# Two convolution stages, each followed by a top-two routed expert layer

A Trainium2 kernel in raw Bass, and a series of changes to it. Each change is traced through the code, then its result is given.

The kernel runs in phases: a normalised 7-tap convolution, a router that places tokens in expert regions, an expert phase over `BLOCKS` = 152 blocks of 128 rows, and then a second convolution, routing and expert pass. In `conv0_phase` the sync engine streams `CIN` = 26 weight slices through a ring of `WRING` = 4, the scalar and vector engines split weights and pixels into high and low parts, and the tensor engine sums their products in four PSUM accumulators. In the expert pipeline each block is loaded into one of eight `xg` slots, transposed, split, multiplied, activated, transposed again, multiplied and scattered out. Its PSUM tensors `ps_x`, `ps_h`, `ps_ht` and `ps_y` come in pairs chosen by the parity of the block. Every engine has its own instruction stream, and semaphore counts, one per block or slice, order writers against readers.

## The inputs

The reference program's inputs, by name, type and shape:

~~~text
x: float32 [16, 128, 24, 24]
L0_conv_codebook: float32 [1024]
L0_conv_bias: float32 [128]
L0_ffn_Wg: float32 [128, 8]
L0_ffn_W1: float32 [8, 128, 512]
L0_ffn_W2: float32 [8, 512, 128]
L1_conv_bias: float32 [128]
L1_conv_up_filter: float32 [12]
L1_conv_down_filter: float32 [12]
L1_ffn_router_w: float32 [128, 8]
L1_ffn_w1: float32 [8, 128, 256]
L1_ffn_w2: float32 [8, 256, 128]
L1_ffn_w3: float32 [8, 128, 256]
~~~

## The kernel

This version passes the check below. Parts that the changes do not touch are left out, as marked.

~~~python
from contextlib import ExitStack, contextmanager
import numpy as np
import concourse.bass as bass
from concourse import mybir
F32 = mybir.dt.float32
F32R = mybir.dt.float32r
BF16 = mybir.dt.bfloat16
I32 = mybir.dt.int32
U32 = mybir.dt.uint32
ALU = mybir.AluOpType
ACT = mybir.ActivationFunctionType
AX = mybir.AxisListType
P = 128
IMAGES, SIDE = 16, 24
PIXELS = SIDE * SIDE
TOKENS = IMAGES * PIXELS
TILES = TOKENS // P
EXPERTS = 8
FF = 512
BLOCKS = 2 * TILES + EXPERTS
TABLE = BLOCKS + 8
REGION = TOKENS + P
SPARE = TABLE - 2 * TILES
PAY = 132
DEST, WEIGHT = P, P + 1
NORM_STEPS, PICK_STEPS, PLACE_STEPS = 3, 5, 4
CGS, CIN = 5, 26
CP = CGS * SIDE
LAST_CIN = P - CIN * (CGS - 1)
LAST_P = (CGS - 1) * SIDE
TAPS, HALO = 7, 3
WPAD = SIDE + 2 * HALO
NW = SIDE * IMAGES
KLEN = TAPS * CP
WRING, NRING = 4, 3
ROWS = 5
TPX = ROWS * SIDE
QT = 5
IG = 4
IMAGE_GROUPS = IMAGES // IG
GROUPS = IMAGE_GROUPS * QT
NC = IG * P
CHOICES = 2 * IG
ANSWERS = GROUPS * TPX * CHOICES
FIR = 12
UP = 58
PAIRS = UP // 2
PPX = 2 * UP
N_UP = 2 * ROWS + 4
N_DOWN = 2 * ROWS
GAIN = float(np.sqrt(2.0))
@contextmanager
def stage_semaphores(nc, prefix):
    taken = []
    def named(name):
        taken.append(nc.alloc_semaphore(name=prefix + name))
# ... lines 57 to 60 left out
def pixels(q):
    return (ROWS if q < QT - 1 else SIDE - ROWS * (QT - 1)) * SIDE
def tile_of(dram, ig, q):
    v = dram.rearrange("(n p) c -> p n c", p=PIXELS)
    return v[q * TPX:q * TPX + pixels(q), bass.ds(ig * IG, IG), :]
# ... lines 66 to 71 left out
def last_user(n, ring, turn):
    return n - ring if n >= ring else max(m for m in range(turn) if m % ring == n) - turn
def groups(eng, step, between=None):
    for q in range(QT):
# ... lines 76 to 78 left out
    with eng.Fori(1, IMAGE_GROUPS) as ig:
        for q in range(QT):
            step(ig, q)
def before(ig, q):
    if q:
        return ig, q - 1
    return None if isinstance(ig, int) and ig == 0 else (ig - 1, QT - 1)
class Chain:
    def __init__(self, eng, sem, base=0):
        self.eng, self.sem, self.base, self.n = eng, sem, base, 0
# ... lines 89 to 92 left out
def conv0_phase(nc, io, r, xs, x):
    with ExitStack() as ctx:
        sb = lambda n, s, d=F32: ctx.enter_context(nc.sbuf_tensor(n, s, d))
        sem = ctx.enter_context(stage_semaphores(nc, ""))
        cen = sb("c0_cen", [P, NW, CIN])
        part, rstd = sb("c0_part", [P, NW]), sb("c0_rstd", [P, NW])
        wring = sb("c0_w", [P, WRING, KLEN])
        wh, wl = sb("c0_wh", [P, 2, KLEN], F32R), sb("c0_wl", [P, 2, KLEN], F32R)
        nrm = sb("c0_nrm", [P, NRING, IMAGE_GROUPS, WPAD, IG])
        ph, pl = sb("c0_ph", [P, 2, IMAGE_GROUPS, WPAD, IG], F32R), sb("c0_pl", [P, 2, IMAGE_GROUPS, WPAD, IG], F32R)
        bias, check, osign = sb("c0_bias", [P, CIN]), sb("c0_check", [P, NW]), sb("c0_osign", [P, 2])
        mean_w, before_f = sb("c0_meanw", [P, CP]), sb("before_f", [P, P])
        sq = r.x[:].rearrange("p g t c -> p (g t c)")[:, 0:NW * CIN].rearrange("p (n c) -> p n c", c=CIN)
        ps_stat = [ctx.enter_context(nc.psum_tensor(f"c0_ps{i}", [P, 512], F32)) for i in range(4)]
        ps = [ctx.enter_context(nc.psum_tensor(f"c0_acc{i}", [P, 512], F32)) for i in range(4)]
        mean_w_in, consts_in, route_consts, blank_in = sem("c0_mean_w_in"), sem("c0_consts_in"), sem("c0_route_consts"), sem("c0_blank_in")
        x_in = [sem(f"c0_x_in{i}") for i in range(4)]
        w_in = [sem(f"c0_w_in{i}") for i in range(WRING)]
        (cleared, ones_set, summed, mean_ready, centred, squared, var_summed, var_ready, var_eps, std_ready, inverted, rstd_ready,
         before_ready) = (sem("c0_" + n) for n in ("cleared", "ones", "summed", "mean", "centred", "squared", "var_summed", "var",
                                                   "var_eps", "std", "inverted", "rstd", "before"))
        wh_ready, w_free, normed, ph_ready, split_ready, acc_ready, scaled, acc_free = (
            sem("c0_" + n) for n in ("wh", "w_free", "normed", "ph", "split", "acc", "scaled", "acc_free"))
        Q = NW // 4
        quarter = lambda q: slice(q * Q, (q + 1) * Q)
        block = ctx.enter_context(nc.Block())
        @block.sync
        def _(sp):
            for q in range(4):
                sp.dma_start(x[0:CP, quarter(q), :], io["xh"][:, quarter(q), :]).then_inc(x_in[q], 16)
            for i in range(CIN):
                if i >= WRING:
                    sp.wait_ge(w_free, i - WRING + 1)
                sp.dma_start(wring[0:CP, i % WRING, :], io["w0"][i]).then_inc(w_in[i % WRING], 16)
            sp.wait_ge(route_consts, 16 * 9)
            sp.wait_ge(blank_in, 16)
        @block.gpsimd
        def _(pool):
            nc.gpsimd.memset(sq[LAST_P:CP, :, LAST_CIN:CIN], 0.0).then_inc(cleared, 1)
            pool.wait_ge(cleared, 1)
            nc.gpsimd.memset(nrm[:, :, :, 0:HALO, :].rearrange("p s g w t -> p (s g) w t"), 0.0).then_inc(cleared, 1)
            nc.gpsimd.memset(nrm[:, :, :, HALO + SIDE:, :].rearrange("p s g w t -> p (s g) w t"), 0.0).then_inc(cleared, 1)
            nc.gpsimd.memset(r.ones[:], 1.0).then_inc(ones_set, 1)
            pool.wait_ge(cleared, 3)
            pool.wait_ge(ones_set, 1)
            pool.wait_ge(rstd_ready, 1)
            for i in range(CIN):
                if i >= NRING:
                    pool.wait_ge(split_ready, i - NRING + 1)
                nc.gpsimd.tensor_tensor(nrm[0:CP, i % NRING, :, HALO:HALO + SIDE, :].rearrange("p g w t -> p g (w t)"),
                                        cen[0:CP, :, i].rearrange("p (g n) -> p g n", g=IMAGE_GROUPS),
                                        rstd[0:CP, :].rearrange("p (g n) -> p g n", g=IMAGE_GROUPS), ALU.mult).then_inc(normed, 1)
        @block.scalar
        def _(act):
            act.dma_start(mean_w[0:CP], io["mean_w"]).then_inc(mean_w_in, 16)
            for dst, name in ((bias[0:CP], "bias0"), (check[0:CP], "check"), (osign[0:CP], "osign")):
                act.dma_start(dst, io[name]).then_inc(consts_in, 16)
            for dst, name in ((r.ident[:], "ident"), (before_f[:], "before"), (r.region[:], "region"),
                              (r.wg[:, 0, :], "wg0"), (r.wg[:, 1, :], "wg1"), (r.block_no[:], "block_no"), (r.dest[:], "dest")):
                act.dma_start(dst, io[name]).then_inc(route_consts, 16)
            act.dma_start(r.iota8[:].rearrange("p a e -> p (a e)"), io["iota8"]).then_inc(route_consts, 16)
            act.dma_start(r.blank[:].rearrange("p e c -> p (e c)"), io["blank"]).then_inc(route_consts, 16)
            act.dma_start(xs[EXPERTS * REGION:, :], io["blank_rows"]).then_inc(blank_in, 16)
            def square(q):
                act.wait_ge(centred, q + 1)
                nc.scalar.activation(sq[0:CP, quarter(q), 0:LAST_CIN], cen[0:CP, quarter(q), 0:LAST_CIN], ACT.Square)
                nc.scalar.activation(sq[0:LAST_P, quarter(q), LAST_CIN:CIN], cen[0:LAST_P, quarter(q), LAST_CIN:CIN], ACT.Square
                                     ).then_inc(squared, 1)
            def high_w(i):
                act.wait_ge(w_in[i % WRING], 16 * (i // WRING + 1))
                if i >= 2:
                    act.wait_ge(acc_ready, i - 1)
                nc.scalar.activation(wh[0:CP, i % 2], wring[0:CP, i % WRING], ACT.Copy).then_inc(wh_ready, 1)
            def high_x(i):
                act.wait_ge(normed, i + 1)
                nc.scalar.activation(ph[0:CP, i % 2], nrm[0:CP, i % NRING], ACT.Copy).then_inc(ph_ready, 1)
            def scale_out(i):
                act.wait_ge(acc_ready, i + 1)
                acc = ps[i % 4][0:CP, 0:NW].rearrange("p (a b t) -> p a b t", b=2, t=IG)
                for odd in range(2):
                    ins = nc.scalar.activation(acc[:, :, odd, :], acc[:, :, odd, :], ACT.Identity, bias=bias[0:CP, i:i + 1],
                                               scale=osign[0:CP, (i + odd) % 2:(i + odd) % 2 + 1])
                ins.then_inc(scaled, 1)
            for q in range(4):
                square(q)
            act.wait_ge(var_eps, 1)
            nc.scalar.activation(rstd[0:CP], rstd[0:CP], ACT.Sqrt).then_inc(std_ready, 1)
            for i in range(2):
                high_w(i)
            act.wait_ge(cleared, 3)
            high_x(0)
            act.wait_ge(consts_in, 48)
            for i in range(CIN):
                if i + 1 < CIN:
                    if i + 1 >= 2:
                        high_w(i + 1)
                    high_x(i + 1)
                if i:
                    scale_out(i - 1)
            scale_out(CIN - 1)
        @block.tensor
        def _(pe):
            pe.wait_ge(mean_w_in, 16)
            def mean(q):
                pe.wait_ge(summed, q + 1)
                nc.tensor.matmul(ps_stat[q][0:CP, 0:Q], mean_w[0:CP], part[0:CP, quarter(q)], start=True, stop=True
                                 ).then_inc(mean_ready, 1)
            def variance(q):
                pe.wait_ge(var_summed, q + 1)
                nc.tensor.matmul(ps_stat[q][0:CP, Q:2 * Q], mean_w[0:CP], part[0:CP, quarter(q)], start=True, stop=True
                                 ).then_inc(var_ready, 1)
            for q in range(4):
                mean(q)
                if q >= 2:
                    variance(q - 2)
            variance(2)
            variance(3)
            for i in range(CIN):
                h = i % 2
                pe.wait_ge(split_ready, i + 1)
                if i >= 4:
                    pe.wait_ge(acc_free, i - 3)
                parts = ((wh, ph), (wl, ph), (wh, pl))
                for n in range(3 * TAPS):
                    kw, (w, v) = n // 3, parts[n % 3]
                    ins = nc.tensor.matmul(ps[i % 4][0:CP, 0:NW], w[0:CP, h, kw * CP:(kw + 1) * CP], v[0:CP, h, :, kw:kw + SIDE, :].rearrange("p g w t -> p g (w t)"),
                                           start=n == 0, stop=n == 3 * TAPS - 1)
                ins.then_inc(acc_ready, 1)
        @block.vector
        def _(dve):
# ... lines 223 to 230 left out
            def sum_squares(q):
                if q == 0:
                    dve.wait_ge(cleared, 1)
                dve.wait_ge(squared, q + 1)
                nc.vector.tensor_reduce(part[0:CP, quarter(q)], sq[0:CP, quarter(q), :], AX.X, ALU.add).then_inc(var_summed, 1)
            def add_eps(q):
                dve.wait_ge(var_ready, q + 1)
                return nc.vector.tensor_scalar(rstd[0:CP, quarter(q)], ps_stat[q][0:CP, Q:2 * Q], 1e-6, None, ALU.add)
            def low_w(i):
                dve.wait_ge(wh_ready, i + 1)
                nc.vector.tensor_tensor(wl[0:CP, i % 2], wring[0:CP, i % WRING], wh[0:CP, i % 2].bitcast(F32), ALU.subtract
                                        ).then_inc(w_free, 1)
            def low_x(i):
                dve.wait_ge(ph_ready, i + 1)
                nc.vector.tensor_tensor(pl[0:CP, i % 2], nrm[0:CP, i % NRING], ph[0:CP, i % 2].bitcast(F32), ALU.subtract
                                        ).then_inc(split_ready, 1)
            def add_out(i):
                dve.wait_ge(scaled, i + 1)
                nc.vector.tensor_tensor(x[0:CP, :, i], ps[i % 4][0:CP, 0:NW], x[0:CP, :, i], ALU.add).then_inc(acc_free, 1)
            add_up(0)
            add_up(1)
            centre(0)
            add_up(2)
            centre(1)
            sum_squares(0)
            add_up(3)
            centre(2)
            sum_squares(1)
            centre(3)
            sum_squares(2)
            add_eps(0)
            add_eps(1)
            sum_squares(3)
            add_eps(2)
            add_eps(3).then_inc(var_eps, 1)
            dve.wait_ge(route_consts, 16 * 9)
            nc.vector.tensor_copy(r.before[:], before_f[:]).then_inc(before_ready, 1)
            dve.wait_ge(consts_in, 48)
            dve.wait_ge(std_ready, 1)
            nc.vector.reciprocal(rstd[0:CP], rstd[0:CP]).then_inc(inverted, 1)
            dve.wait_ge(inverted, 1)
            nc.vector.tensor_tensor(rstd[0:CP], rstd[0:CP], check[0:CP], ALU.mult).then_inc(rstd_ready, 1)
            low_w(0)
            low_w(1)
            low_x(0)
            for i in range(CIN):
                if i + 1 < CIN:
                    if i + 1 >= 2:
                        low_w(i + 1)
                    low_x(i + 1)
                if i:
                    add_out(i - 1)
            add_out(CIN - 1)
            dve.wait_ge(acc_free, CIN)
            dve.wait_ge(before_ready, 1)
class Routing:
    def __init__(self, nc, ctx):
        sb = lambda n, s, d=F32: ctx.enter_context(nc.sbuf_tensor(n, s, d))
        self.x = sb("x", [P, GROUPS, IG, P])
        self.ident = sb("ident", [P, P])
        self.before = sb("before", [P, P], BF16)
        self.ones = sb("ones", [P, P], BF16)
        self.blank = sb("blank", [P, EXPERTS, PAY])
        self.iota8 = sb("iota8", [P, CHOICES, EXPERTS])
        self.region = sb("region", [P, IG * EXPERTS])
        self.block_no = sb("block_no", [1, TABLE])
        self.dest = sb("dest", [P, GROUPS, CHOICES], I32)
        self.wg = sb("wg", [P, 2, EXPERTS])
        self.table = sb("table", [1, 2, TABLE], I32)
        self.gh = sb("gh", [P, N_UP * PPX], F32R)
        self.gl = sb("gl", [P, N_UP * PPX], F32R)
        self.down = sb("down", [P, N_DOWN * TPX])
class ExpertWeights:
    def __init__(self, nc, ctx, layer):
        sb = lambda n, d=F32: ctx.enter_context(nc.sbuf_tensor(f"{n}_{layer}", [P, EXPERTS * FF], d))
        self.w1h, self.w1l, self.w2 = sb("w1h", F32R), sb("w1l", F32R), sb("w2")
        self.w1f = self.w1l[:].bitcast(F32)
def weights_load(wt, eng, io, layer, w_in):
    k2 = FF // P if layer == 0 else FF // P // 2
    eng.dma_start(wt.w1f, io[f"w1_{layer}"].rearrange("p e f -> p (e f)")).then_inc(w_in, 16)
    eng.dma_start(wt.w2[:].rearrange("p (e k) -> p e k", e=EXPERTS)[:, :, 0:k2 * P],
                  io[f"w2_{layer}"].rearrange("p e c d -> p e (c d)")).then_inc(w_in, 16)
class Norm:
    def __init__(self, nc, ctx, sem, name, eps):
        sb = lambda n, s: ctx.enter_context(nc.sbuf_tensor(f"{name}_{n}", s, F32))
# ... lines 316 to 356 left out
class Router:
    def __init__(self, nc, ctx, sem, r, layer, xs, one_table=True):
        sb = lambda n, s, d=F32: ctx.enter_context(nc.sbuf_tensor(f"r{layer}_{n}", s, d))
        ps = lambda n: ctx.enter_context(nc.psum_tensor(f"r{layer}_ps_{n}", [P, 512], F32))
        self.nc, self.r, self.layer, self.xs = nc, r, layer, xs
        self.norm = Norm(nc, ctx, sem, f"ln{layer}", 1e-5)
        self.xn = sb("xn", [P, QT, 2, IG, PAY])
# ... lines 364 to 386 left out
def route_dest(ro, dve, ig, q):
# ... lines 388 to 391 left out
    ro.nc.vector.tensor_copy(
        ro.xn[0:px, q, :, :, DEST].bitcast(I32),
        ro.r.dest[0:px, bass.ds(QT * ig + q, 1), :].rearrange("p a (t k) -> p k (a t)", k=2))
def route_normalise(ro, dve, ig, q):
    px = pixels(q)
# ... lines 397 to 410 left out
def route_turn(ro, pe, ig, q):
# ... lines 412 to 414 left out
    for t in range(IG):
        ins = ro.nc.tensor.transpose(ro.ps_t[:, t * P:t * P + px], ro.xn[0:px, q, 0, t, 0:P], ro.r.ident[0:px, 0:px])
    ins.then_inc(ro.turned, 1)
def route_copy_turned(ro, act, ig, q):
# ... lines 419 to 423 left out
def route_logits(ro, pe, ig, q):
# ... lines 425 to 427 left out
    for t in range(IG):
        ins = ro.nc.tensor.matmul(ro.ps_l[0:px, t * EXPERTS:(t + 1) * EXPERTS], ro.xnt[:, t, 0:px],
                                    ro.r.wg[:, ro.layer, :], start=True, stop=True)
    ins.then_inc(ro.logits_ready, 1)
def route_pick(ro, dve, ig, q):
# ... lines 433 to 453 left out
def route_ranks(ro, pe, ig, q, tb=None):
# ... lines 455 to 464 left out
    nc.tensor.matmul(out(0), ro.r.ones[:, 0:px], ro.earlier[:].unsqueeze(1).to_broadcast([P, IG, EXPERTS]),
                     start=False, stop=True).then_inc(ro.rank_ready, 1)
def route_place(ro, dve, ig, q):
    nc, px, g = ro.nc, pixels(q), QT * ig + q
# ... lines 469 to 496 left out
def route_make_table(ro, dve):
# ... lines 498 to 500 left out
    ch.after(nc.vector.tensor_copy(ro.count[:], ro.ps_rank[:, 0:EXPERTS]))
    nc.vector.tensor_tensor(ro.tail_i[:], ro.count[0:1], r.region[0:1, 0:EXPERTS], ALU.add).then_inc(ro.tail_ready, 1)
    ch.after(nc.vector.tensor_scalar(ro.nblk_i[:], ro.count[:], float(P - 1), None, ALU.add))
    ch.after(nc.vector.tensor_scalar(ro.nblk_i[:], ro.nblk_i[:], 7, None, ALU.arith_shift_right))
# ... lines 505 to 527 left out
FIRST_REST = (IMAGE_GROUPS - 2, 1)
class Tables:
    PART = 64
    REST = TABLE - PART
    PACKED = PART - (EXPERTS - 1)
    TABLE_END = TABLE - PACKED
    def __init__(self, nc, ctx, sem, ro, r, room):
        sb = lambda n, s, d=F32: ctx.enter_context(nc.sbuf_tensor(f"tables_{n}", s, d))
# ... lines 536 to 547 left out
def tables_chain(tb, dve):
    ch = Chain(dve, tb.chain, tb.steps)
    return ch
# ... lines 551 to 605 left out
def tables_rest(tb, dve, step):
    nc, ro, r, ch = tb.nc, tb.ro, tb.r, tables_chain(tb, dve)
    if step == 0:
        need(dve, ro.counted, 1)
        ch.after(nc.vector.tensor_copy(ro.count[0:1], ro.ps_rank[0:1, 0:EXPERTS]))
        nc.vector.tensor_tensor(ro.tail_i[:], ro.count[0:1], r.region[0:1, 0:EXPERTS], ALU.add).then_inc(ro.tail_ready, 1)
        ch.after(nc.vector.tensor_scalar(tb.n_i[:], ro.count[0:1], float(P - 1), None, ALU.add))
        ch.after(nc.vector.tensor_scalar(tb.n_i[:], tb.n_i[:], 7, None, ALU.arith_shift_right))
# ... lines 614 to 626 left out
def route_store_tail(ro, sp, e):
    if e == 0:
        sp.wait_ge(ro.tail_ready, 1)
    end = sp.value_load(ro.tail_i[0:1, e:e + 1], min_val=0, max_val=EXPERTS * REGION - P)
    sp.dma_start(ro.xs[bass.ds(end, P), :], ro.r.blank[:, e, :]).then_inc(ro.tails, 16)
def route_finish(ro, pool):
    for q in range(QT):
        pool.wait_ge(ro.scattered[q], 16 * CHOICES * IMAGE_GROUPS)
def route0_phase(nc, io, r, wt, xs, c0_x, x1d):
    with ExitStack() as ctx:
        sem = ctx.enter_context(stage_semaphores(nc, "r0_"))
        ro = Router(nc, ctx, sem, r, 0, xs)
        fa, fb = (ctx.enter_context(nc.sbuf_tensor(n, [P, N_UP * PPX], F32)) for n in ("factor_a", "factor_b"))
        down_b = ctx.enter_context(nc.sbuf_tensor("down_b", [P, N_DOWN * TPX], F32))
# ... lines 641 to 647 left out
        LAST = (IMAGE_GROUPS - 1, QT - 1)
        @block.sync
        def _(sp):
            store_x(sp, 0)
            def load(ig, q):
                if q == 0:
                    sp.wait_ge(x_out[ig], 16)
                if ig:
                    sp.wait_ge(ro.norm.applied, QT * (ig - 1) + q + 1)
                for cg in range(CGS):
                    cw = CIN if cg < CGS - 1 else LAST_CIN
                    sp.dma_start(r.x[0:pixels(q), QT * ig + q, :, cg * CIN:cg * CIN + cw],
                                 x1d[ig, cg, ROWS * q:ROWS * q + pixels(q) // SIDE].rearrange("h w t c -> (h w) t c")[:, :, 0:cw]
                                 ).then_inc(x_in[q], 16)
            def load_weights():
                for dst, name in ((fa, "up_a"), (fb, "up_b"), (r.down, "down_a"), (down_b, "down_b")):
                    sp.dma_start(dst[:], io[name].rearrange("p m k -> p (m k)")).then_inc(factors_in, 16)
                weights_load(wt, sp, io, 0, w_in)
            for q in range(QT):
                load(0, q)
            load_weights()
            for ig in range(1, IMAGE_GROUPS):
                for q in range(QT):
                    load(ig, q)
            for e in range(EXPERTS):
                route_store_tail(ro, sp, e)
            sp.wait_ge(ro.tails, 16 * EXPERTS)
        @block.scalar
        def _(act):
            act.wait_ge(x_out[0], 16)
            for ig in range(1, IMAGE_GROUPS):
                store_x(act, ig)
            def step(ig, q):
                last = before(ig, q)
                norm_root(ro.norm, act, ig, q)
                if last:
                    route_exponent(ro, act, *last)
                route_copy_rows(ro, act, ig, q)
                route_copy_turned(ro, act, ig, q)
            groups(act, step)
            route_exponent(ro, act, *LAST)
            act.wait_ge(w_in, 32)
            nc.scalar.activation(wt.w1h[:], wt.w1f, ACT.Copy).then_inc(w_split, 1)
            act.wait_ge(g_ready, 1)
            nc.scalar.activation(r.gh[:], fa[:], ACT.Copy).then_inc(gh_ready, 1)
        @block.gpsimd
        def _(pool):
            route_clear(ro, pool)
            groups(pool, lambda ig, q: route_scatter(ro, pool, ig, q))
            route_finish(ro, pool)
        @block.tensor
        def _(pe):
            def step(ig, q):
                last = before(ig, q)
                if last:
                    route_ranks(ro, pe, *last)
                route_turn(ro, pe, ig, q)
                route_logits(ro, pe, ig, q)
            groups(pe, step)
            route_ranks(ro, pe, *LAST)
            route_count_all(ro, pe)
        @block.vector
        def _(dve):
            def step(ig, q):
                last = before(ig, q)
                need(dve, x_in[q], 16 * CGS * (ig + 1), ro.norm.beat)
                norm_measure(ro.norm, dve, ig, q, r.x[0:pixels(q), bass.ds(QT * ig + q, 1)].rearrange("p a t c -> p (a t) c"))
                if last:
                    route_pick(ro, dve, *last)
                norm_scale(ro.norm, dve, ig, q)
                route_normalise(ro, dve, ig, q)
                if last:
                    route_place(ro, dve, *last)
            groups(dve, step)
            route_pick(ro, dve, *LAST)
            dve.wait_ge(factors_in, 64)
            nc.vector.scalar_tensor_tensor(fa[:], fa[:], 4.0, fb[:], ALU.mult, ALU.mult).then_inc(g_ready, 1)
            route_place(ro, dve, *LAST)
            route_make_table(ro, dve)
            nc.vector.tensor_tensor(r.down[:], r.down[:], down_b[:], ALU.mult)
            dve.wait_ge(gh_ready, 1)
            nc.vector.tensor_tensor(r.gl[:], fa[:], r.gh[:].bitcast(F32), ALU.subtract)
            dve.wait_ge(w_split, 1)
            nc.vector.tensor_tensor(wt.w1l[:], wt.w1f, wt.w1h[:].bitcast(F32), ALU.subtract)
class Experts:
    U, AHEAD = 8, 7
    STEPS = BLOCKS // U
    def __init__(self, nc, sem, r, wt, layer, xs, ys, sbuf, psum, turn_b=None):
        self.nc, self.r, self.wt, self.layer, self.xs, self.ys, self.turn_b = nc, r, wt, layer, xs, ys, turn_b
        self.chunks = FF // P if layer == 0 else FF // P // 2
        self.hid = self.chunks * P
        self.xg, self.dest, self.weight, self.xh, self.xl, self.gate, self.h, self.ht, self.y = sbuf
        self.ps_x, self.ps_h, self.ps_ht, self.ps_y = psum
        self.x_in = [sem(f"x_in{s}") for s in range(self.U)]
        self.stored = [sem(f"stored{s}") for s in range(self.U)]
        (self.x_turned, self.x_split, self.h_ready, self.gated, self.hid_ready, self.h_turned, self.ht_ready, self.y_done,
         self.y_ready, self.hi_done, self.pool_beat) = (
            sem(n) for n in ("x_turned", "x_split", "h_ready", "gated", "hid_ready", "h_turned", "ht_ready", "y_done",
                             "y_ready", "hi_done", "pool_beat"))
    def written_out(self, step):
# ... lines 748 to 750 left out
    def steps(self, eng, step, second_part=None):
        for s in range(self.U):
            step(0, s, True)
        begin = 1
        if second_part is not None:
            with eng.Fori(1, self.turn_b) as it:
                for s in range(self.U):
                    step(it, s, False)
            second_part()
            begin = self.turn_b
        with eng.Fori(begin, self.STEPS) as it:
            for s in range(self.U):
                step(it, s, False)
def experts_load(ex, sp, second_part=None, besides=None):
    U, AHEAD = ex.U, ex.AHEAD
    row = lambda b: sp.value_load(ex.r.table[0:1, 0, bass.ds(b, 1)], min_val=0, max_val=EXPERTS * REGION + (SPARE - 1) * P)
    def load(b, slot, again):
        start = row(b)
        if again:
            sp.wait_ge(ex.x_split, b - U + 1)
        sp.dma_start(ex.xg[:, slot, :], ex.xs[bass.ds(start, P), :]).then_inc(ex.x_in[slot], 16)
    for s in range(AHEAD):
        load(s, s, False)
    def step(it, s, first):
        b = U * it + s
        load(b + AHEAD, (s + AHEAD) % U, not first or s + AHEAD >= U)
        if first and besides is not None:
            besides(s)
    ex.steps(sp, step, second_part)
    for s in range(U):
        sp.wait_ge(ex.x_in[s], 16 * (ex.STEPS + (1 if s < AHEAD else 0)))
def experts_scatter(ex, pool):
    U = ex.U
    def step(it, s, first):
        pool.wait_ge(ex.y_ready, U * it + s + 1)
        pool.sem_inc(ex.pool_beat, 1)
        ex.nc.gpsimd.indirect_dma_start(ex.ys, bass.IndirectOffsetOnAxis(ap=ex.dest[:, s:s + 1], axis=0),
                                        ex.y[:, s, :], None).then_inc(ex.stored[s], 16)
    ex.steps(pool, step)
    for s in range(U):
        pool.wait_ge(ex.stored[s], 16 * ex.STEPS)
def experts_multiply(ex, pe, second_part=None, room=None, before_steps=None):
    nc, U, wt, r, chunks = ex.nc, ex.U, ex.wt, ex.r, ex.chunks
    x_turned, x_split, h_ready, hid_ready, h_turned, ht_ready, y_done, y_ready = (
        ex.x_turned, ex.x_split, ex.h_ready, ex.hid_ready, ex.h_turned, ex.ht_ready, ex.y_done, ex.y_ready)
    def experts_from(b):
        return pe.value_load(r.table[0:1, 1, bass.ds(b, 1)], min_val=0, max_val=EXPERTS ** 8 - 1)
    def weights_of(experts, n):
        return ((experts >> (3 * n)) & (EXPERTS - 1)) * FF
    def turn_x(b, s, turn_no, early):
        if early and room is not None:
            room("x", s)
        pe.wait_ge(ex.x_in[s % U], 16 * (turn_no + 1))
        if not early:
            pe.wait_ge(x_split, b - 1)
        nc.tensor.transpose(ex.ps_x[s % 2][:, 0:P], ex.xg[:, s % U, 0:P], r.ident[:]).then_inc(x_turned, 1)
    def first_product(b, s, w, early):
        if early and room is not None:
            room("h", s)
        pe.wait_ge(x_split, b + 1)
        if not early:
            pe.wait_ge(hid_ready, b - 1)
        i = s % 2
        nc.tensor.matmul(ex.ps_h[i][:], ex.xl[:, i, :], wt.w1h[:, bass.ds(w, FF)], start=True, stop=False)
        nc.tensor.matmul(ex.ps_h[i][:], ex.xh[:, i, :], wt.w1l[:, bass.ds(w, FF)], start=False, stop=False)
        nc.tensor.matmul(ex.ps_h[i][:], ex.xh[:, i, :], wt.w1h[:, bass.ds(w, FF)], start=False, stop=True
                         ).then_inc(h_ready, 1)
    def turn_h(b, s, early):
        if early and room is not None:
            room("ht", s)
        pe.wait_ge(hid_ready, b + 1)
        if not early:
            pe.wait_ge(ht_ready, b - 1)
        for c in range(chunks):
            ins = nc.tensor.transpose(ex.ps_ht[s % 2][:, c * P:(c + 1) * P], ex.h[:, s % 2, c * P:(c + 1) * P], r.ident[:])
        ins.then_inc(h_turned, 1)
    def second_product(b, s, w, early):
        if early and room is not None:
            room("y", s)
        pe.wait_ge(ht_ready, b + 1)
        if not early:
            pe.wait_ge(y_ready, b - 1)
        for c in range(chunks):
            ins = nc.tensor.matmul(ex.ps_y[s % 2][:, 0:P], ex.ht[:, s % 2, c * P:(c + 1) * P],
                                   wt.w2[:, bass.ds(w + c * P, P)], start=c == 0, stop=c == chunks - 1)
        ins.then_inc(y_done, 1)
    held = pe.alloc_register(f"e{ex.layer}_experts")
    def hold_experts(b):
        pe.reg_load(held, r.table[0:1, 1, bass.ds(b, 1)])
    w = {}
    hold_experts(0)
    experts = pe.snap(held, min_val=0, max_val=EXPERTS ** 8 - 1)
    for s in range(2):
        w[s + 1] = weights_of(experts, s)
    for s in range(2):
        turn_x(s, s, 0, True)
    for s in range(2):
        first_product(s, s, w[s + 1], True)
    turn_x(2, 2, 0, False)
    if before_steps is not None:
        before_steps()
    def step(it, s, first):
        b = U * it + s
        turn_h(b, s, first and s < 2)
        turn_x(b + 3, s + 3, it + (1 if s + 3 >= U else 0), False)
        if s == 0:
            begin = 1 if first else 0
            experts = pe.snap(held, min_val=0, max_val=EXPERTS ** 8 - 1)
            for n in range(8):
                w[begin + n] = weights_of(experts, n)
        if not (first and s == 0):
            second_product(b - 1, s - 1, w[s], first and s < 3)
        first_product(b + 2, s + 2, w[s + 3], False)
        if s == 3:
            begin = 9 if first else 8
            experts = experts_from(8 if first else b + 4)
            for n in range(begin, U + 3):
                w[n] = weights_of(experts, n - begin)
        if s == U - 1:
            hold_experts(b)
    ex.steps(pe, step, second_part)
    second_product(BLOCKS - 1, U - 1, weights_of(pe.snap(held, min_val=0, max_val=EXPERTS ** 8 - 1), 0), False)
def experts_activate(ex, act):
    nc, U, layer = ex.nc, ex.U, ex.layer
    def activate(b, s, early):
        act.wait_ge(ex.h_ready, b + 1)
        i = s % 2
        if layer:
            if not early:
                act.wait_ge(ex.hid_ready, b - 1)
            nc.scalar.activation(ex.gate[:, i, :], ex.ps_h[i][:, 0:ex.hid], ACT.Silu).then_inc(ex.gated, 1)
        else:
            if not early:
                act.wait_ge(ex.h_turned, b - 1)
            nc.scalar.activation(ex.h[:, i, :], ex.ps_h[i][:], ACT.Silu).then_inc(ex.hid_ready, 1)
    def answer(b, s):
        act.wait_ge(ex.y_done, b + 1)
        nc.scalar.activation(ex.y[:, s % U, :], ex.ps_y[s % 2][:, 0:P], ACT.Copy,
                             scale=ex.weight[:, s % U:s % U + 1]).then_inc(ex.y_ready, 1)
    activate(0, 0, True)
    activate(1, 1, True)
    def step(it, s, first):
        b = U * it + s
        if not (first and s == 0):
            answer(b - 1, s - 1)
        activate(b + 2, s + 2, False)
    ex.written_out(step)
    answer(BLOCKS - 1, U - 1)
def experts_split(ex, dve, besides=None):
    nc, U, layer, hid = ex.nc, ex.U, ex.layer, ex.hid
    def split(b, s, turn_no, early):
        dve.wait_ge(ex.x_turned, b + 1)
        if not early:
            dve.wait_ge(ex.h_ready, b - 1)
        i, slot = s % 2, s % U
        if not isinstance(turn_no, int) or turn_no:
            dve.wait_ge(ex.stored[slot], 16 * turn_no)
        nc.vector.tensor_copy(ex.dest[:, slot:slot + 1], ex.xg[:, slot, DEST:DEST + 1].bitcast(I32))
        nc.vector.tensor_copy(ex.weight[:, slot:slot + 1], ex.xg[:, slot, WEIGHT:WEIGHT + 1])
        nc.vector.tensor_copy(ex.xh[:, i, :], ex.ps_x[i][:, 0:P]).then_inc(ex.hi_done, 1)
        dve.wait_ge(ex.hi_done, b + 1)
        nc.vector.tensor_tensor(ex.xl[:, i, :], ex.ps_x[i][:, 0:P], ex.xh[:, i, :].bitcast(F32), ALU.subtract
                                ).then_inc(ex.x_split, 1)
    def gate_product(b, s, early):
        dve.wait_ge(ex.gated, b + 1)
        if not early:
            dve.wait_ge(ex.h_turned, b - 1)
        i = s % 2
        nc.vector.tensor_tensor(ex.h[:, i, :], ex.gate[:, i, :], ex.ps_h[i][:, hid:2 * hid], ALU.mult
                                ).then_inc(ex.hid_ready, 1)
    split(0, 0, 0, True)
    split(1, 1, 0, True)
    split(2, 2, 0, False)
    if layer:
        gate_product(0, 0, True)
    def step(it, s, first):
        b = U * it + s
        dve.wait_ge(ex.h_turned, b + 1)
        if not (first and s < 2):
            dve.wait_ge(ex.y_done, b - 1)
        nc.vector.tensor_copy(ex.ht[:, s % 2, :], ex.ps_ht[s % 2][:, 0:hid]).then_inc(ex.ht_ready, 1)
        if layer:
            gate_product(b + 1, s + 1, first and s == 0)
        split(b + 3, s + 3, it + (s + 3) // U, False)
        if first and besides is not None:
            besides(s)
    ex.written_out(step)
    if layer:
        gate_product(BLOCKS + 1, U + 1, False)
def expert0_phase(nc, r, wt, xs, ys):
    with ExitStack() as ctx:
        sb = lambda n, s, d=F32: ctx.enter_context(nc.sbuf_tensor(f"e0_{n}", s, d))
        sem = ctx.enter_context(stage_semaphores(nc, "e0_"))
        ps = lambda n: [ctx.enter_context(nc.psum_tensor(f"e0_ps_{n}{i}", [P, 512], F32)) for i in range(2)]
        U = Experts.U
        sbuf = (sb("xg", [P, U, PAY]), sb("dest", [P, U], I32), sb("weight", [P, U]), sb("xh", [P, 2, P], F32R),
                sb("xl", [P, 2, P], F32R), None, sb("h", [P, 2, FF]), sb("ht", [P, 2, FF]), sb("y", [P, U, P]))
        ex = Experts(nc, sem, r, wt, 0, xs, ys, sbuf, (ps("x"), ps("h"), ps("ht"), ps("y")))
        block = ctx.enter_context(nc.Block())
        @block.sync
        def _(sp):
            experts_load(ex, sp)
        @block.gpsimd
        def _(pool):
            experts_scatter(ex, pool)
        @block.tensor
        def _(pe):
            experts_multiply(ex, pe)
        @block.scalar
        def _(act):
            experts_activate(ex, act)
        @block.vector
        def _(dve):
            experts_split(ex, dve)
class Answers:
    def __init__(self, nc, ctx, sem, r, ys, ring):
        self.nc, self.r, self.ring = nc, r, ring
        self.places = ys[0:ANSWERS].rearrange("(g p n) c -> p g (n c)", p=TPX, n=CHOICES)
        self.y = ctx.enter_context(nc.sbuf_tensor(f"answers_{ring}", [P, ring, IG, 2, P], F32))
# ... lines 970 to 976 left out
def answers_add(an, eng, vector, ig, q):
    px, s, g = pixels(q), q % an.ring, QT * ig + q
    per_turn = len(range(s, QT, an.ring))
    x = an.r.x[0:px, bass.ds(g, 1)].rearrange("p a t c -> p (a t) c")
    need(eng, an.y_in[s], 16 * (per_turn * ig + q // an.ring + 1), an.beat)
# ... lines 982 to 984 left out
def conv1_expert1_phase(nc, io, r, wt, xs, ys):
    with ExitStack() as ctx:
        sb = lambda n, s, d=F32: ctx.enter_context(nc.sbuf_tensor(f"c1_{n}", s, d))
# ... lines 988 to 990 left out
        R, ARING = 10, 3
        BATCHES = (PAIRS + 1) // 2
# ... lines 993 to 995 left out
        a, c = sb("a", [P, ARING, 2, NC]), sb("c", [P, R, NC])
        ro = Router(nc, ctx, sem, r, 1, xs, one_table=False)
        tb = Tables(nc, ctx, sem, ro, r, a[0:1].rearrange("p b t n -> p (b t n)"))
        ps_y = [ctx.enter_context(nc.psum_tensor(f"c1_py{i}", [P, 512], F32)) for i in range(2)]
        ps_z = [ctx.enter_context(nc.psum_tensor(f"c1_pz{i}", [P, 512], F32)) for i in range(3)]
# ... lines 1001 to 1004 left out
        AHEAD = 7
        LAG = 8
        up_w = lambda m: slice(m * PPX, (m + 1) * PPX)
        last_pair = lambda q: min(ROWS * q + 2 * ROWS - 1, PAIRS - 1)
        MEASURE, ROOT, SCALE, HIGH, SPLIT = ([ROWS * q - n for q in range(QT)] for n in (8, 6, 5, 4, 3))
        DOWN = [last_pair(q) + LAG for q in range(QT)]
        after = lambda n: [s + n for s in DOWN]
        U = Experts.U
# ... lines 1013 to 1024 left out
        ALL = IMAGE_GROUPS
# ... lines 1026 to 1045 left out
        def _(sp):
            sp.wait_ge(xf_clear, 1)
            for i in range(2):
                sp.dma_start(xf[TPX:TPX + 1, i], io["bias1"]).then_inc(bias_in, 16)
            for q in range(2):
                answers_load(an, sp, 0, q)
            weights_load(wt, sp, io, 1, w_in)
            for q in range(2, QT):
                answers_load(an, sp, 0, q)
            with sp.Fori(1, IMAGE_GROUPS) as ig:
                for q in range(QT):
                    answers_load(an, sp, ig, q)
            sp.wait_ge(tb.part_ready, 2)
            for q in range(QT):
                sp.wait_ge(ro.scattered[q], 16 * CHOICES * (FIRST_REST[0] + (1 if q < FIRST_REST[1] else 0)))
            sp.wait_ge(down_done, PAIRS * ALL)
            def tails(s):
                for e in ([], [0], [1], [2], [3], [4], [5], [6, 7])[s]:
                    route_store_tail(ro, sp, e)
            def second_part():
                sp.wait_ge(tb.rest_ready, 2)
                sp.wait_ge(ro.tails, 16 * EXPERTS)
                for q in range(QT):
                    sp.wait_ge(ro.scattered[q], 16 * CHOICES * ALL)
            experts_load(ex, sp, second_part, tails)
        @block.gpsimd
        def _(pool):
            nc.gpsimd.memset(xf[:], 0.0).then_inc(xf_clear, 1)
            def add(ig, q):
                if not isinstance(ig, int) or ig < IMAGE_GROUPS:
                    answers_add(an, pool, nc.gpsimd, ig, q)
            def turn(ig):
                for q in range(QT):
                    add(ig + (q + AHEAD) // QT, (q + AHEAD) % QT)
                    route_scatter(ro, pool, ig, q)
            for n in range(AHEAD):
                add(n // QT, n % QT)
            route_clear(ro, pool)
            turn(0)
            with pool.Fori(1, IMAGE_GROUPS - 2) as ig:
                turn(ig)
            turn(IMAGE_GROUPS - 2)
            turn(IMAGE_GROUPS - 1)
            experts_scatter(ex, pool)
# ... lines 1090 to 1133 left out
            def room(what, s):
                if what == "x" and s == 0 or what == "ht":
                    pe.wait_ge(z_added, QT * ALL)
                elif what == "x":
                    pe.wait_ge(ro.xnt_ready, QT * ALL)
                elif what == "h":
                    pe.wait_ge(y_copied, PAIRS * ALL)
                    pe.wait_ge(w_low, EXPERTS)
                elif s % 2 == 0:
                    pe.wait_ge(ro.picked_ready, QT * ALL)
                else:
                    pe.wait_ge(ro.tail_ready, 1)
# ... lines 1146 to 1206 left out
            def low_x(ig, q):
                px = pixels(q)
                need(dve, xh_ready, QT * ig + q + 1)
                nc.vector.tensor_tensor(xl[0:px, q], xf[0:px, q % 2], xh[0:px, q].bitcast(F32), ALU.subtract
                                        ).then_inc(xl_ready, 1)
# ... lines 1212 to 1266 left out
        def _(sp):
            groups(sp, lambda ig, q: answers_load(an, sp, ig, q))
        @block.vector
        def _(dve):
            groups(dve, lambda ig, q: answers_add(an, dve, nc.vector, ig, q))
        @block.scalar
        def _(act):
            def store(ig, q):
                need(act, an.added, QT * ig + q + 1)
                act.dma_start(tile_of(out, ig, q), r.x[0:pixels(q), bass.ds(QT * ig + q, 1)].rearrange("p a t c -> p (a t) c")
                              ).then_inc(stored, 16)
            groups(act, store)
            act.wait_ge(stored, 16 * GROUPS)
# ... lines 1280 to 1349 left out
def metaformer(nc, io, out):
    dram = lambda n, rows, cols: nc.dram_tensor(n, (rows, cols), F32).ap()
    x1 = nc.dram_tensor("x1", (IMAGE_GROUPS, CGS, SIDE, SIDE, IG, CIN), F32).ap()
    xs, ys = dram("routed", EXPERTS * REGION + SPARE * P, PAY), dram("answers", ANSWERS + (EXPERTS + SPARE) * P, P)
    with ExitStack() as ctx:
        r = Routing(nc, ctx)
        with ExitStack() as inner:
            x = inner.enter_context(nc.sbuf_tensor("c0_x", [P, NW, CIN], F32))
# ... lines 1358 to 1365 left out
def kernel(**inputs):
# ... lines 1367 to 1370 left out
    io = {k[3:]: nc.dram_tensor(k, v.shape, mybir.dt.from_np(v.dtype), kind="ExternalInput").ap() for k, v in arrays.items()}
    out = nc.dram_tensor("out", (TOKENS, P), F32, kind="ExternalOutput").ap()
# ... lines 1373 to 1376 left out
~~~

## The check

Each version is built for the chip and then run in the instruction-level simulator with its race detector on. The run must end, and the outputs must be finite and agree with the reference within bounds. A version can fail by a data race (a PSUM bank conflict among them), a semaphore race, a deadlock, NaN or inf, wrong values, a read of memory that it has not written, or a refusal by the build. The simulator fills memory that was never written with NaN and refuses most reads of bytes that still belong to an earlier tile.

## Change 1, to the kernel above

~~~diff
--- before.py
+++ after.py
@@ -808,8 +808,6 @@
         if early and room is not None:
             room("h", s)
         pe.wait_ge(x_split, b + 1)
-        if not early:
-            pe.wait_ge(hid_ready, b - 1)
         i = s % 2
         nc.tensor.matmul(ex.ps_h[i][:], ex.xl[:, i, :], wt.w1h[:, bass.ds(w, FF)], start=True, stop=False)
         nc.tensor.matmul(ex.ps_h[i][:], ex.xh[:, i, :], wt.w1l[:, bass.ds(w, FF)], start=False, stop=False)
~~~

The change removes the wait on `hid_ready` from `first_product`, which writes `ps_h[i]`, and leaves the wait on `x_split` there. Two things are to be checked: whether an earlier wait of the tensor engine on `hid_ready` covers block `b - 2` at each `first_product(b)` that is not early, and whether `hid_ready` counts the last read of `ps_h[i]` in both layers.

`first_product` with `early` false is called only from `step`, as `first_product(b + 2, s + 2, w[s + 3], False)`. For that block the removed line asked for `hid_ready` at `(b + 2) - 1`, which is `b + 1`. The same `step` opens with `turn_h(b, s, first and s < 2)`, whose unconditional `pe.wait_ge(hid_ready, b + 1)` stands earlier in the tensor engine's one stream. In step 0, block 2 needs count 1 and `turn_h` of block 0 has waited for 1. Both calls sit in one body, so every loop turn keeps this order, and the same count is still waited for.

`ps_h[i]` alternates between two tensors, so block `b + 2` overwrites block `b`. In layer 0 the Silu activation from `ex.ps_h[i][:]` into `ex.h` is the only reader, and it increments `hid_ready`. In layer 1 the activation reads `0:ex.hid` and increments `gated`; `gate_product` waits for `gated` at `b + 1`, reads `hid:2 * hid` and then increments `hid_ready`. Count `b + 1` therefore follows the last read of block `b` in both layers, before the `start=True` matmul.

Verdict: it passes the check.

Result: the version passed the check.

## Change 2, to the kernel above

~~~diff
--- before.py
+++ after.py
@@ -118,12 +118,23 @@
         block = ctx.enter_context(nc.Block())
         @block.sync
         def _(sp):
+            later = ((r.ident[:], "ident"), (before_f[:], "before"), (r.region[:], "region"), (r.wg[:, 0, :], "wg0"),
+                     (r.wg[:, 1, :], "wg1"), (r.block_no[:], "block_no"), (r.dest[:], "dest"),
+                     (r.iota8[:].rearrange("p a e -> p (a e)"), "iota8"), (r.blank[:].rearrange("p e c -> p (e c)"), "blank"))
+            def later_constant(n):
+                if n < len(later):
+                    dst, name = later[n]
+                    sp.dma_start(dst, io[name]).then_inc(route_consts, 16)
+                elif n == len(later):
+                    sp.dma_start(xs[EXPERTS * REGION:, :], io["blank_rows"]).then_inc(blank_in, 16)
             for q in range(4):
                 sp.dma_start(x[0:CP, quarter(q), :], io["xh"][:, quarter(q), :]).then_inc(x_in[q], 16)
             for i in range(CIN):
                 if i >= WRING:
                     sp.wait_ge(w_free, i - WRING + 1)
                 sp.dma_start(wring[0:CP, i % WRING, :], io["w0"][i]).then_inc(w_in[i % WRING], 16)
+                if i >= 2 * WRING:
+                    later_constant(i - 2 * WRING)
             sp.wait_ge(route_consts, 16 * 9)
             sp.wait_ge(blank_in, 16)
         @block.gpsimd
@@ -147,12 +158,6 @@
             act.dma_start(mean_w[0:CP], io["mean_w"]).then_inc(mean_w_in, 16)
             for dst, name in ((bias[0:CP], "bias0"), (check[0:CP], "check"), (osign[0:CP], "osign")):
                 act.dma_start(dst, io[name]).then_inc(consts_in, 16)
-            for dst, name in ((r.ident[:], "ident"), (before_f[:], "before"), (r.region[:], "region"),
-                              (r.wg[:, 0, :], "wg0"), (r.wg[:, 1, :], "wg1"), (r.block_no[:], "block_no"), (r.dest[:], "dest")):
-                act.dma_start(dst, io[name]).then_inc(route_consts, 16)
-            act.dma_start(r.iota8[:].rearrange("p a e -> p (a e)"), io["iota8"]).then_inc(route_consts, 16)
-            act.dma_start(r.blank[:].rearrange("p e c -> p (e c)"), io["blank"]).then_inc(route_consts, 16)
-            act.dma_start(xs[EXPERTS * REGION:, :], io["blank_rows"]).then_inc(blank_in, 16)
             def square(q):
                 act.wait_ge(centred, q + 1)
                 nc.scalar.activation(sq[0:CP, quarter(q), 0:LAST_CIN], cen[0:CP, quarter(q), 0:LAST_CIN], ACT.Square)
@@ -280,6 +285,8 @@
                     low_x(i + 1)
                 if i:
                     add_out(i - 1)
+            dve.wait_ge(route_consts, 16 * 9)
+            nc.vector.tensor_copy(r.before[:], before_f[:]).then_inc(before_ready, 1)
             add_out(CIN - 1)
             dve.wait_ge(acc_free, CIN)
             dve.wait_ge(before_ready, 1)
~~~

The change moves the routing-constant and `blank_rows` loads from the scalar queue into the sync engine's weight loop, and adds a second `route_consts` wait and `r.before` copy on the vector engine. Two things are to be checked: whether `later_constant` issues all ten loads within `CIN` turns, and whether every vector-engine wait on `route_consts` can be met given the `w_free` waits ahead of those loads.

The call `later_constant(i - 2 * WRING)` runs from `i` = 8, with `n` = 0. The tuple `later` has nine entries, so they go out in turns 8 to 16, and `blank_rows` follows as `n` = 9 in turn 17. `CIN` is 26, so the loop has room for all ten, and nine increments of 16 make the 144 that is waited for.

The vector engine still has its first `dve.wait_ge(route_consts, 16 * 9)` right after `add_eps(3)`, ahead of `reciprocal` and of `low_w(0)`. Only `low_w` increments `w_free`, so `w_free` is 0 while that wait stands. The sync engine loads slices 0 to 3 freely, but at `i` = 4 it waits for `w_free` at 4 - 4 + 1 = 1. The first routing constant is issued only in turn 8, behind `w_free` at 5, so `route_consts` is 0 against 144.

The circle is closed: the vector engine needs nine loads, the sync engine needs a `low_w` before it can reach them, and that `low_w` follows the vector engine's wait. `rstd_ready` stays 0 as well, which holds the GpSimd multiplies. The added second wait follows every `low_w` and would be met, but it is never reached.

Verdict: it deadlocks.

Result: the version deadlocked.

~~~text
DeadlockException: Deadlock detected!
simulate(): machine quiescent with 54 timeline(s) still parked — deadlock:
  core 0 I-1052: parked on SemWait { wait: SyncWait { sync_type: semaphore, id: 102, ant_name: Some("c0_route_consts"), wait_mode: sem_ge_imm, wait_value: Some(144), wait_reg: None }, receive_overhead_ns: 7 }
  core 0 I-1054: parked on DeviceAcquire { device: Engine { engine: DVE, component: WAIT_STAGE }, role: OTHER, parts: DeviceParts { mask: 65535, mode: 0 } }
  core 0 I-126: parked on SemWait { wait: SyncWait { sync_type: semaphore, id: 123, ant_name: Some("c0_rstd"), wait_mode: sem_ge_imm, wait_value: Some(1), wait_reg: None }, receive_overhead_ns: 35 }
  core 0 I-127: parked on DeviceAcquire { device: Engine { engine: Pool, component: WAIT_STAGE }, role: OTHER, parts: DeviceParts { mask: 65535, mode: 0 } }
[cut]
~~~

## Change 3, to the kernel above

~~~diff
--- before.py
+++ after.py
@@ -118,12 +118,23 @@
         block = ctx.enter_context(nc.Block())
         @block.sync
         def _(sp):
+            later = ((r.ident[:], "ident"), (before_f[:], "before"), (r.region[:], "region"), (r.wg[:, 0, :], "wg0"),
+                     (r.wg[:, 1, :], "wg1"), (r.block_no[:], "block_no"), (r.dest[:], "dest"),
+                     (r.iota8[:].rearrange("p a e -> p (a e)"), "iota8"), (r.blank[:].rearrange("p e c -> p (e c)"), "blank"))
+            def later_constant(n):
+                if n < len(later):
+                    dst, name = later[n]
+                    sp.dma_start(dst, io[name]).then_inc(route_consts, 16)
+                elif n == len(later):
+                    sp.dma_start(xs[EXPERTS * REGION:, :], io["blank_rows"]).then_inc(blank_in, 16)
             for q in range(4):
                 sp.dma_start(x[0:CP, quarter(q), :], io["xh"][:, quarter(q), :]).then_inc(x_in[q], 16)
             for i in range(CIN):
                 if i >= WRING:
                     sp.wait_ge(w_free, i - WRING + 1)
                 sp.dma_start(wring[0:CP, i % WRING, :], io["w0"][i]).then_inc(w_in[i % WRING], 16)
+                if i >= 2 * WRING:
+                    later_constant(i - 2 * WRING)
             sp.wait_ge(route_consts, 16 * 9)
             sp.wait_ge(blank_in, 16)
         @block.gpsimd
@@ -147,12 +158,6 @@
             act.dma_start(mean_w[0:CP], io["mean_w"]).then_inc(mean_w_in, 16)
             for dst, name in ((bias[0:CP], "bias0"), (check[0:CP], "check"), (osign[0:CP], "osign")):
                 act.dma_start(dst, io[name]).then_inc(consts_in, 16)
-            for dst, name in ((r.ident[:], "ident"), (before_f[:], "before"), (r.region[:], "region"),
-                              (r.wg[:, 0, :], "wg0"), (r.wg[:, 1, :], "wg1"), (r.block_no[:], "block_no"), (r.dest[:], "dest")):
-                act.dma_start(dst, io[name]).then_inc(route_consts, 16)
-            act.dma_start(r.iota8[:].rearrange("p a e -> p (a e)"), io["iota8"]).then_inc(route_consts, 16)
-            act.dma_start(r.blank[:].rearrange("p e c -> p (e c)"), io["blank"]).then_inc(route_consts, 16)
-            act.dma_start(xs[EXPERTS * REGION:, :], io["blank_rows"]).then_inc(blank_in, 16)
             def square(q):
                 act.wait_ge(centred, q + 1)
                 nc.scalar.activation(sq[0:CP, quarter(q), 0:LAST_CIN], cen[0:CP, quarter(q), 0:LAST_CIN], ACT.Square)
@@ -263,8 +268,6 @@
             sum_squares(3)
             add_eps(2)
             add_eps(3).then_inc(var_eps, 1)
-            dve.wait_ge(route_consts, 16 * 9)
-            nc.vector.tensor_copy(r.before[:], before_f[:]).then_inc(before_ready, 1)
             dve.wait_ge(consts_in, 48)
             dve.wait_ge(std_ready, 1)
             nc.vector.reciprocal(rstd[0:CP], rstd[0:CP]).then_inc(inverted, 1)
@@ -280,6 +283,8 @@
                     low_x(i + 1)
                 if i:
                     add_out(i - 1)
+            dve.wait_ge(route_consts, 16 * 9)
+            nc.vector.tensor_copy(r.before[:], before_f[:]).then_inc(before_ready, 1)
             add_out(CIN - 1)
             dve.wait_ge(acc_free, CIN)
             dve.wait_ge(before_ready, 1)
@@ -801,8 +806,6 @@
         if early and room is not None:
             room("x", s)
         pe.wait_ge(ex.x_in[s % U], 16 * (turn_no + 1))
-        if not early:
-            pe.wait_ge(x_split, b - 1)
         nc.tensor.transpose(ex.ps_x[s % 2][:, 0:P], ex.xg[:, s % U, 0:P], r.ident[:]).then_inc(x_turned, 1)
     def first_product(b, s, w, early):
         if early and room is not None:
~~~

The change moves the routing-constant loads into the sync engine's weight loop, moves the `r.before` copy to just before the last `add_out`, and drops the `x_split` wait from `turn_x`. Two things are to be checked: whether the `w_free` counts ahead of those loads are reached without `route_consts`, and whether `split` has finished with each `ps_x` buffer before `turn_x` overwrites it.

The nine constants go out in turns 8 to 16 and `blank_rows` in turn 17, behind `w_free` counts 5 to 14. `low_w` makes these counts after `wh_ready`; `high_w` needs `w_in` and `acc_ready`; the matmuls need `split_ready` and `acc_free`; `low_x` needs `ph_ready`, `high_x` needs `normed`, and the multiplies need `rstd_ready`. `rstd` takes `consts_in` from three loads still on the scalar queue. The only vector wait on `route_consts` now follows the loop, so all 26 `low_w` calls precede it. `add_out(24)` also precedes it, giving `acc_free` 25 against the tensor engine's largest demand, 22. The DMA page of the Trainium skill says only a full 16 means a transfer landed; 144 means all nine have, before `before_f` is read.

In step `b`, `turn_x` of block `b + 3` overwrites the `ps_x` tensor of block `b + 1`. Step `b - 1` issued `first_product` of that block, which waits for `x_split` at `b + 2`, the increment on `split`'s last read. Before the steps, blocks 0 and 1 wait for 1 and 2, covering blocks 2 and 3.

Verdict: it passes the check.

Result: the version passed the check.
